# A change to a kernel

A Trainium2 kernel in raw Bass. Each change is traced through the code before it is run; then its result is given, and at the end why.

## The inputs

From the reference program:

~~~python
kernel_name = 'mk_adaln_d2_jaxref_r8_2ec0ef'
~~~

The reference program's inputs, by name, type and shape:

~~~text
L0_attn_x: float32 [8, 256, 512]
L0_attn_A_log: float32 [512, 16]
L0_attn_D: float32 [512]
L0_attn_x_proj_w: float32 [48, 512]
L0_attn_dt_proj_w: float32 [512, 16]
L0_attn_dt_proj_b: float32 [512]
L0_ffn_Wg: float32 [1376, 512]
L0_ffn_Wu: float32 [1376, 512]
L0_ffn_Wd: float32 [512, 1376]
L0_ffn_ag: float32 [1376]
L0_ffn_au: float32 [1376]
L0_ffn_ad: float32 [512]
L0_c: float32 [8, 512]
L0_wmod: float32 [512, 3072]
L1_attn_wq: float32 [512, 512]
L1_attn_wk: float32 [512, 512]
L1_attn_wv: float32 [512, 512]
L1_attn_wo: float32 [512, 512]
L1_ffn_w12: float32 [1024, 512]
L1_ffn_b12: float32 [1024]
L1_ffn_w3: float32 [512, 512]
L1_ffn_b3: float32 [512]
L1_c: float32 [8, 512]
L1_wmod: float32 [512, 3072]
~~~

## The kernel

This version passes the check below. Parts that the changes do not touch are left out, as marked.

~~~python
from contextlib import ExitStack
import numpy as np
from concourse import mybir
F32 = mybir.dt.float32
F32R = mybir.dt.float32r
BF16 = mybir.dt.bfloat16
I32 = mybir.dt.int32
ALU = mybir.AluOpType
ACT = mybir.ActivationFunctionType
AX = mybir.AxisListType
NB, T, D = 8, 256, 512
P = 128
KT = D // P
TT = T // P
NS, DTR = 16, 16
XPR = DTR + 2 * NS
INTER = 1376
MI = (INTER + P - 1) // P
LAST = INTER - (MI - 1) * P
GU = 2 * INTER
W0C = KT * GU + MI * D
EPS = 1e-5
HALF = 2
DR, WR, GR, HR = 2, 3, 2, 3
W0S = 2048
NH = NS // HALF
H, HD = 32, 16
# ... lines 28 to 34 stand in the diff
            ("wmod", 4), ("w0", 4), ("wmod", 5)] + [("w0", j) for j in range(5, W0N)]
SA, CA, GA, SB, CB, GB = range(6)
class Signal:
    def __init__(self, nc, ctx, name, per, ahead=0):
        self.sem = ctx.enter_context(nc.semaphore(name))
        self.per, self.ahead = per, ahead
    def at(self, b, k, back=0):
        return b * self.per + (self.ahead + k - back * self.per)
def wait(eng, signal, b, k):
    eng.wait_ge(signal.sem, signal.at(b, k))
def before(eng, signal, b, k):
    if not (isinstance(b, int) and b == 0):
        eng.wait_ge(signal.sem, signal.at(b, k, back=1))
def program(nc, io, out):
    scratch = lambda n, s: nc.dram_tensor(n, s, F32, kind="Internal").ap()
    scr = {
# ... lines 51 to 55 left out
        "qk": scratch("s_qk", (2, 2, D, T)),
    }
    with ExitStack() as ctx:
        w0 = ctx.enter_context(nc.sbuf_tensor("w0", [P, W0C], F32R))
        flag = ctx.enter_context(nc.sbuf_tensor("flag", [1, 1], I32))
        prologue(nc, io, scr, w0, flag)
        whole_weights(nc, io, scr, w0, flag)
        layer0(nc, io, scr, w0, flag)
    layer1(nc, io, scr, out)
def prologue(nc, io, scr, w0, flag):
    with ExitStack() as ctx:
        sb = lambda n, s, d=F32: ctx.enter_context(nc.sbuf_tensor(n, s, d))
        sem = lambda n: ctx.enter_context(nc.semaphore(n))
        wm = sb("wm", [P, 4, KT, 2 * D])
        raw = sb("raw", [P, 3, W0S])
# ... lines 71 to 82 left out
        pr = ctx.enter_context(nc.psum_tensor("pr", [P, 6, D], F32))
        pc = ctx.enter_context(nc.psum_tensor("pc", [P, 24, NB], F32))
        px = ctx.enter_context(nc.psum_tensor("px", [P, D], F32))
# ... lines 86 to 88 left out
        silu_c, rows_ps, rows_sb, cols_ps, cols_sb, step, stored = (
            sem(n) for n in ("silu_c", "rows_ps", "rows_sb", "cols_ps", "cols_sb", "mod_step", "stored"))
        rounded, compared, counted, sum_ps, flagged = (
            sem(n) for n in ("rounded", "compared", "counted", "sum_ps", "flagged"))
        block = ctx.enter_context(nc.Block())
        w0_cols = lambda j: slice(W0S * j, min(W0S * (j + 1), W0C))
        w0_len = lambda j: min(W0S, W0C - W0S * j)
        @block.sync
        def _(sp):
            sp.dma_start(cT[:], io["cT"]).then_inc(c_in, 16)
            sp.dma_start(ident[:], io["ident"]).then_inc(c_in, 16)
            def wmod(j):
                if j >= 4:
                    sp.wait_ge(rows_ps, j - 3)
                l, g = j // 3, j % 3
                sp.dma_start(wm[:, j % 4], io[f"wmod{l}"][:, :, g * 2 * D:(g + 1) * 2 * D]
                             ).then_inc(wm_in[j % 4], 16)
            def weights(j):
                if j >= 3:
                    sp.wait_ge(compared, j - 2)
                sp.dma_start(raw[:, j % 3, 0:w0_len(j)], io["w0"][:, w0_cols(j)]).then_inc(raw_in[j % 3], 16)
            for what, j in ARRIVALS:
                (wmod if what == "wmod" else weights)(j)
                if (what, j) == ("wmod", 2):
                    sp.dma_start(adr[:], io["ad"].partition_broadcast(NB)).then_inc(v_in, 16)
                    sp.dma_start(b3r[:], io["b3"].partition_broadcast(NB)).then_inc(v_in, 16)
            for l in range(2):
                sp.wait_ge(rows_sb, 6 * (l + 1))
                if l == 0:
                    sp.dma_start(scr["rows"][0], gated[:, 0]).then_inc(stored, 16)
                else:
                    sp.dma_start(scr["rows"][1], rows[:, 1, GA]).then_inc(stored, 16)
                    sp.dma_start(scr["rows"][2], rows[:, 1, GB]).then_inc(stored, 16)
                    sp.dma_start(scr["rows"][3], gated[:, 1]).then_inc(stored, 16)
                sp.wait_ge(cols_sb, l + 1)
                sp.dma_start(scr["cols"][l].rearrange("b p c -> p b c"), cols[:, l]).then_inc(stored, 16)
            sp.wait_ge(stored, 16 * 6)
        @block.scalar
        def _(act):
            act.wait_ge(c_in, 32)
            act.activation(scT[:], cT[:], ACT.Silu).then_inc(silu_c, 1)
            for j in range(W0N):
                act.wait_ge(raw_in[j % 3], 16 * (j // 3 + 1))
                act.copy(w0[:, w0_cols(j)], raw[:, j % 3, 0:w0_len(j)]).then_inc(rounded, 1)
        @block.tensor
        def _(pe):
            pe.wait_ge(c_in, 32)
            pe.wait_ge(silu_c, 1)
            for j in range(6):
                l = j // 3
                pe.wait_ge(wm_in[j % 4], 16 * (j // 4 + 1))
                if j >= 3:
                    pe.wait_ge(rows_sb, 2 * (j - 2))
                for g in range(2):
                    for k in range(KT):
                        ins = pe.matmul(pr[0:NB, 2 * (j % 3) + g, :], scT[:, l, k, :],
                                        wm[:, j % 4, k, g * D:(g + 1) * D], start=(k == 0), stop=(k == KT - 1))
                ins.then_inc(rows_ps, 1)
                if j % 3 == 2:
                    pe.wait_ge(rows_sb, 6 * (l + 1))
                    if l == 1:
                        pe.wait_ge(cols_sb, 1)
                    for m in range(24):
                        ins = pe.transpose(pc[:, m, :], rows[:, l, m // KT, (m % KT) * P:(m % KT + 1) * P],
                                           ident[0:NB, 0:NB])
                    ins.then_inc(cols_ps, 1)
            pe.wait_ge(counted, 3)
            pe.matmul(px[0:1, 0:1], inexact[:, W0N:W0N + 1], ones[:], start=True, stop=True).then_inc(sum_ps, 1)
        @block.vector
        def _(dve):
# ... lines 159 to 191 left out
            def check(j):
                dve.wait_ge(rounded, j + 1)
                src = raw[:, j % 3, 0:w0_len(j)]
# ... lines 195 to 204 left out
def whole_weights(nc, io, scr, w0, flag):
    with ExitStack() as ctx:
        copied = ctx.enter_context(nc.semaphore("w0_copied"))
        block = ctx.enter_context(nc.Block())
        @block.sync
        def _(sp):
            with sp.register("sp_inexact") as reg:
                sp.reg_load(reg, flag[0:1, 0:1])
                n_inexact = sp.snap(reg)
                with sp.If(n_inexact != 0):
                    sp.dma_start(scr["w0"], io["w0"]).then_inc(copied, 16)
                    sp.wait_ge(copied, 16)
                    sp.dma_start(w0[:].bitcast(F32), scr["w0"]).then_inc(copied, 16)
                    sp.wait_ge(copied, 32)
def layer0(nc, io, scr, w0, flag):
    with ExitStack() as ctx:
        sb = lambda n, s, d=F32: ctx.enter_context(nc.sbuf_tensor("l0_" + n, s, d))
        S = lambda n, per, ahead=0: Signal(nc, ctx, "l0_" + n, per, ahead)
# ... lines 223 to 257 left out
        xr = sb("xr", [P, TT, D])
        h2 = xr[:].rearrange("p a (c t) -> p (a c) t", c=2)
        x1 = sb("x1", [P, TT, D])
# ... lines 261 to 268 left out
        tp = ctx.enter_context(nc.psum_tensor("tp", [P, TT, D], F32))
        ys = ctx.enter_context(nc.psum_tensor("ys", [P, KT, T], F32))
        gu = ctx.enter_context(nc.psum_tensor("gu", [P, GR, 2, T], F32))
        op = ctx.enter_context(nc.psum_tensor("op", [P, TT, D], F32))
# ... lines 273 to 307 left out
        block = ctx.enter_context(nc.Block())
        late = MI - 2
        tiles_of = [([], []), ([], []), ([], [0]), ([1], [2]), ([3], [4]), ([5], [6]), ([7], []), ([8], [])]
        inputs = (("stats1", 0), ("norm1", 1), ("features", 2), ("proj", 3), ("z", 3), ("softplus", 4), ("log", 5), ("dt", 6), ("first", 7))
        def body(bo, bs, bf, bp, part):
            for c in range(CH):
                if bs is not None:
                    part("scan", bs, c)
                if c == 0:
                    if bo is not None:
                        part("keep", bo, 0)
                    if bf is not None:
                        part("gate", bf, 0)
                if c == 1 and bf is not None:
                    part("norm2", bf, 0)
                if c < 2 and bo is not None:
                    part("inner", bo, late + c)
                if c == 2 and bo is not None:
                    part("out", bo, 0)
                if bf is not None:
                    for m in tiles_of[c][0]:
                        part("inner", bf, m)
                if bs is not None:
                    part("after", bs, c)
                if c == 1 and bo is not None:
                    part("last", bo, 0)
                if bf is not None:
                    if c == 0:
                        part("x1", bf, 0)
                    if c == 1:
                        part("h2", bf, 0)
                    for m in tiles_of[c][1]:
                        part("inner", bf, m)
                if bp is not None:
                    for name, at in inputs:
                        if at == c:
                            part(name, bp, 0)
        def whole(eng, part):
            for name, at in inputs:
                part(name, 0, 0)
            body(None, 0, None, 1, part)
            body(None, 1, 0, 2, part)
            with eng.Fori(2, NB - 1) as b:
                body(b - 2, b, b - 1, b + 1, part)
            body(NB - 3, NB - 1, NB - 2, None, part)
            body(NB - 2, None, NB - 1, None, part)
            body(NB - 1, None, None, None, part)
        @block.sync
        def _(sp):
            for t, s in ((xpw, "xpw"), (dtw, "dtw"), (vecs, "vecs"), (A, "A_log"), (ident, "ident")):
                sp.dma_start(t[:], io[s]).then_inc(const_in.sem, 16)
            for s in (x2_out, *bc_in):
                sp.sem_inc(s.sem, s.ahead)
            def broadcast_bc(b, h):
                before(sp, w_ready, b, (h + 1) * KT)
                for t, o in ((Bb, 0), (Cb, NS)):
                    sp.dma_start(t[:, h].rearrange("p n t -> p (n t)"),
                                 scr["bc"][o + h * NH:o + (h + 1) * NH, :]
                                 .rearrange("n t -> (n t)").partition_broadcast(P)
                                 ).then_inc(bc_in[h].sem, 16)
            def part(step, b, i):
                if step == "stats1":
                    before(sp, dt_ready, b, 1)
                    sp.dma_start(xa[:], io["x"][b].rearrange("(t p) d -> p t d", p=P)
                                 ).then_inc(xa_in.sem, 16)
                    before(sp, h_ready, b, 1)
                    sp.dma_start(colA[:], scr["cols"][0, b]).then_inc(colA_in.sem, 16)
                elif step == "proj":
                    wait(sp, xp_ready, b, 1)
                    before(sp, bc_in[1], b, 32)
                    sp.dma_start(scr["bc"], xp[DTR:XPR, :]).then_inc(bc_out.sem, 16)
                    wait(sp, bc_out, b, 16)
                    broadcast_bc(b, 0)
                elif step == "scan" and i == 0:
                    broadcast_bc(b, 1)
                elif step == "inner" and i == 1:
                    sp.wait_ge(x2_ready.sem, x2_ready.at(b, 0))
                    sp.dma_start(rowG[:], scr["rows"][0, b].partition_broadcast(P)
                                 ).then_inc(rowG_in.sem, 16)
                elif step == "after" and i == 2:
                    before(sp, h2_ready, b, 1)
                    sp.dma_start(xr[:], io["x"][b].rearrange("(t p) d -> p t d", p=P)
                                 ).then_inc(xr_in.sem, 16)
                    before(sp, h2f_ready, b, 1)
                    sp.dma_start(colB[:], scr["cols"][0, b]).then_inc(colB_in.sem, 16)
                elif step == "out":
                    wait(sp, x2_ready, b, 1)
                    sp.dma_start(scr["x2"][b].rearrange("(t p) d -> p t d", p=P), xo[:]
                                 ).then_inc(x2_out.sem, 16)
            whole(sp, part)
            sp.wait_ge(x2_out.sem, x2_out.at(NB - 1, 16))
        @block.gpsimd
        def _(pool):
# ... lines 401 to 410 left out
            def low(b, m):
                r, s = rows_of(m), m % HR
                wait(pool, hhh_ready, b, m + 1)
                pool.tensor_tensor(hhl[0:r, s], hh[0:r, s], hhh[0:r, s].bitcast(F32),
                                   ALU.subtract).then_inc(hhl_ready.sem, 1)
            def part(step, b, i):
                if step == "stats1":
                    rsqrt(b, 0, mv1, ve1, rs1)
                elif step == "x1":
                    rsqrt(b, 1, mv2, ve2, rs2)
                elif step == "h2":
                    wait(pool, h2f_ready, b, 1)
                    pool.tensor_tensor(h2l[:], h2, h2h[:].bitcast(F32), ALU.subtract).then_inc(h2_ready.sem, 1)
                elif step == "after" and i == 2:
                    before(pool, yT_ps, b, 1)
                    wait(pool, colB_in, b, 16)
                    before(pool, yd_ready, b, 1)
                    pool.tensor_tensor(gD[:], vecs[:, KT:2 * KT], colB[:, GA * KT:(GA + 1) * KT], ALU.mult
                                       ).then_inc(gD_ready.sem, 1)
                    wait(pool, gD_ready, b, 1)
                    pool.tensor_tensor(yt[:], hT[:], gD[:].unsqueeze(2).broadcast_to([P, KT, T]), ALU.mult
                                       ).then_inc(yd_ready.sem, 1)
                elif step == "log":
                    wait(pool, um_ready, b, 1)
                    pool.tensor_tensor(e[:], e[:], u[:], ALU.subtract).then_inc(c_ready.sem, 1)
                    wait(pool, c_ready, b, 1)
                    pool.tensor_tensor(zr[:], zr[:], e[:], ALU.add).then_inc(zc_ready.sem, 1)
                elif step == "inner" and i > 0:
                    low(b, i - 1)
                elif step == "last":
                    low(b, MI - 1)
            whole(pool, part)
        @block.scalar
        def _(act):
# ... lines 445 to 458 left out
            def high(b, m):
# ... lines 460 to 462 left out
                act.copy(hhh[0:r, s], hh[0:r, s]).then_inc(hhh_ready.sem, 1)
            def part(step, b, i):
                if step == "features":
# ... lines 466 to 474 left out
                elif step == "proj":
# ... lines 476 to 478 left out
                    act.copy(xp[:], tp[0:XPR, 0, 0:T]).then_inc(xp_ready.sem, 1)
# ... lines 480 to 492 left out
                elif step == "keep":
                    wait(act, x1_ready, b, 1)
                    act.wait_ge(x2_out.sem, x2_out.at(b, 0))
                    act.copy(xo[:], x1[:]).then_inc(kept.sem, 1)
# ... lines 497 to 501 left out
                elif step == "first":
# ... lines 503 to 515 left out
                elif step == "inner":
# ... lines 517 to 521 left out
                    if i > 0:
                        high(b, i - 1)
                elif step == "last":
                    high(b, MI - 1)
            whole(act, part)
        @block.vector
        def _(dve):
# ... lines 529 to 537 left out
            def stats(b, j, src, bn, mv):
# ... lines 539 to 545 left out
            def normalise(b, j, out, src, mv, rs):
                wait(dve, rs_ready[j], b, 1)
                for t in range(TT):
                    ins = dve.tensor_scalar(out[:, t], src[:, t], mv[:, t, 0:1], rs[:, t:t + 1],
                                            ALU.subtract, ALU.mult)
# ... lines 551 to 561 left out
            def part(step, b, i):
                if step == "stats1":
                    wait(dve, xa_in, b, 16)
                    stats(b, 0, xa, bn1, mv1)
                elif step == "norm1":
# ... lines 567 to 578 left out
                elif step == "first":
# ... lines 580 to 601 left out
                elif step == "x1":
# ... lines 603 to 605 left out
                    dve.tensor_tensor(x1[:], xr[:], tp[:], ALU.add).then_inc(x1_ready.sem, 1)
                    wait(dve, x1_ready, b, 1)
                    stats(b, 1, x1, bn2, mv2)
                elif step == "norm2":
                    normalise(b, 1, xr, x1, mv2, rs2)
# ... lines 611 to 628 left out
        @block.tensor
        def _(pe):
# ... lines 631 to 649 left out
            def gate_up(b, m, exact):
# ... lines 651 to 654 left out
                for g in range(2):
                    for k in range(KT):
                        a = k * GU + g * INTER + m * P
                        for part_, last in ((h2h, False), (h2l, k == KT - 1)):
                            wk = w0[:, a:a + r] if exact else w0f[:, a:a + r]
                            hk = part_[:, k] if exact else part_[:, k].bitcast(F32)
                            ins = pe.matmul(gu[0:r, s, g, :], wk, hk, start=(k == 0 and part_ is h2h), stop=last)
                ins.then_inc(gu_ps.sem, 1)
            def project_down(b, m, exact):
# ... lines 664 to 668 left out
                for t in range(TT):
                    ts = slice(t * P, (t + 1) * P)
# ... lines 671 to 678 left out
            def parts(exact):
                def part(step, b, i):
                    if step == "features":
                        wait(pe, xn_ready[0], b, 1)
                        before(pe, z_ready, b, 1)
                        if not (isinstance(b, int) and b < 2):
                            pe.wait_ge(h2f_ready.sem, h2f_ready.at(b, 1, back=2))
                        to_features(xa).then_inc(lnT_ps[0].sem, 1)
                    elif step == "proj":
# ... lines 688 to 698 left out
                    elif step == "gate":
                        sum_states(b, CH - 1)
                        wait(pe, yt_ready, b, 1)
                        wait(pe, z_ready, b, 1 if isinstance(b, int) and b == NB - 1 else 2)
# ... lines 703 to 706 left out
                    elif step == "norm2":
                        wait(pe, xn_ready[1], b, 1)
                        wait(pe, x1_ready, b, 1)
                        to_features(xr).then_inc(lnT_ps[1].sem, 1)
                    elif step == "inner":
                        if i == 0:
                            gate_up(b, 0, exact)
                        if i + 1 < MI:
                            gate_up(b, i + 1, exact)
                        if i >= 2:
                            project_down(b, i - 2, exact)
                    elif step == "last":
                        project_down(b, MI - 2, exact)
                        project_down(b, MI - 1, exact)
                return part
            with pe.register("n_inexact") as reg:
                pe.reg_load(reg, flag[0:1, 0:1])
                n_inexact = pe.snap(reg)
                with pe.If(n_inexact == 0):
# ... lines 726 to 761 stand in the diff
        identb = sb("identb", [P, P], BF16)
        maskb = sb("maskb", [P, P], BF16)
        cs = sb("cs", [P, 2, 2, T])
        b12 = sb("b12", [P, 2 * KT])
        eps = sb("eps", [P, TT])
        mhalf = sb("mhalf", [P, TT])
        one = sb("one", [P, 1])
        scrap = sb("scrap", [P, 1])
        bn = [sb(f"bn{j}", [P, TT, 6]) for j in (1, 2)]
        mv = [sb(f"mv{j}", [P, TT, 2]) for j in (1, 2)]
        ve = [sb(f"ve{j}", [P, TT]) for j in (1, 2)]
        rs = [sb(f"rs{j}", [P, TT]) for j in (1, 2)]
        xa = sb("xa", [P, TT, D])
# ... lines 775 to 778 left out
        raw = work[:, 0:4 * T].rearrange("p (s f t) -> p s f t", s=2, f=2)
        xsin = work[:, 4 * T:8 * T].rearrange("p (s f t) -> p s f t", s=2, f=2)
        rph, rpl = sb("rph", [P, 2, 2, T], F32R), sb("rpl", [P, 2, 2, T], F32R)
        V = sb("V", [P, TT, HP, 3 * HD])
        Qs, Ks = sb("Qs", [P, HP, T], F32R), sb("Ks", [P, HP, T], F32R)
        Pm = work[:].rearrange("p (s r n) -> p s r n", s=PR, r=2)
        PT = sb("PT", [P, TS, 3 * P])
        nm = sb("nm", [P, TT, H])
        sums, rec = sb("sums", [P, TT, H]), sb("rec", [P, TT, H])
        h2h, h2l = sb("h2h", [P, KT, T], F32R), sb("h2l", [P, KT, T], F32R)
        ath, atl = h2h, h2l
        xr = sb("xr", [P, TT, D])
        colB = sb("colB", [P, 24])
        x1 = sb("x1", [P, TT, D])
        fh = sb("fh", [P, 2, T])
# ... lines 794 to 805 stand in the diff
        qs_in, ks_in = S("qs_in", 16 * 6), S("ks_in", 16 * 6)
        out_done = S("out_done", 16, ahead=16)
        bn_done, var_ready = [S(f"bn_done{j}", TT) for j in (1, 2)], [S(f"var_ready{j}", 1) for j in (1, 2)]
        ve_ready, rs_ready = [S(f"ve_ready{j}", 1) for j in (1, 2)], [S(f"rs_ready{j}", 1) for j in (1, 2)]
        xn_ready, lnT_ps = [S(f"xn_ready{j}", 1) for j in (1, 2)], [S(f"lnT_ps{j}", 1) for j in (1, 2)]
        hf_ready, h_ready = S("hf_ready", 1), S("h_ready", 1)
        qk_ps, raw_ready = S("qk_ps", 2 * KT), S("raw_ready", KT)
        sin_ready, cos_ready = S("sin_ready", KT), S("cos_ready", KT)
        rp_ready, rph_ready, rpl_ready = S("rp_ready", KT), S("rph_ready", KT), S("rpl_ready", KT)
        v_ps, v_ready = S("v_ps", 1), S("v_ready", 1)
        s_ps, max_ready, exp_ready = S("s_ps", HP), S("max_ready", HP), S("exp_ready", HP)
        rec_ready, p_ready = S("rec_ready", HP), S("p_ready", HP)
        pT_ps, pT_ready = S("pT_ps", H), S("pT_ready", H)
# ... lines 819 to 825 left out
        block = ctx.enter_context(nc.Block())
        by_side = lambda c: HD ** -0.5 if c < KT // 2 else 1.0
        def body(b, n, part):
            if b is not None:
                for g in range(HP + PR + 1):
                    part("attend", b, g)
                    if g == 0 and n is not None:
                        part("fetch", n, 0)
                    if g == 0 and not (isinstance(b, int) and b == 0):
                        part("down", b - 1, 0)
                    if g == 2:
                        if not (isinstance(b, int) and b == 0):
                            part("out", b - 1, 0)
                        part("load", b, 0)
                    if n is not None and g == 6:
                        part("stats", n, 0)
# ... lines 842 to 852 stand in the diff
            for i in range(2 * KT):
                if n is not None:
                    part("qk", n, i)
                if i == 0 and b is not None:
                    part("xnorm", b, 0)
                if i == 5 and b is not None:
                    part("norm2", b, 0)
                if i == 3 and b is not None:
                    part("h2", b, 0)
                    part("h2_low", b, 0)
            if n is not None:
                part("v", n, 0)
# ... lines 865 to 872 stand in the diff
            body(NB - 1, None, part)
            part("down", NB - 1, 0)
            part("out", NB - 1, 0)
        @block.sync
        def _(sp):
# ... lines 878 to 883 stand in the diff
                stack, arrived = ((Qs, qs_in), (Ks, ks_in))[w]
                before(sp, pv_done, b, H)
                for j in range(3):
                    p0 = 64 * par + HD * j
                    part_ = (j == 2, j == 1)[w]
                    sp.dma_start(stack[p0:p0 + HD].bitcast(F32).rearrange("d g t -> d (g t)"),
                                 scr["qk"][w, int(part_)].rearrange("(d r g) t -> r d (g t)", r=2, d=HD)[par]
                                 ).then_inc(arrived.sem, 16)
            def part(step, b, i):
                if step == "fetch":
                    before(sp, lnT_ps[0], b, 1)
# ... lines 895 to 902 stand in the diff
                    sp.dma_start(rowF[:, 1], scr["rows"][3, b].partition_broadcast(P)).then_inc(rowF1_in.sem, 16)
                elif step == "norm2":
                    wait(sp, oa_ready, b, 1)
                    sp.dma_start(rowF[:, 0], scr["rows"][2, b].partition_broadcast(P)).then_inc(rowF0_in.sem, 16)
                elif step == "qk" and i % 2 == 1:
                    c, s = i // 2, i // 2 % 2
                    w, m = c // 2, c % 2
                    wait(sp, rph_ready, b, c + 1)
                    wait(sp, rpl_ready, b, c + 1)
                    for j, t in enumerate((rph, rpl)):
                        sp.dma_start(scr["qk"][w, j].rearrange("(f m p) t -> m p f t", f=2, p=P)[m],
                                     t[:, s].bitcast(F32)).then_inc(rp_out[s].sem, 16)
                    if c == 2:
                        stacked(b, 0, 0)
                    elif c == 3:
                        stacked(b, 0, 1)
                        stacked(b, 1, 0)
                        stacked(b, 1, 1)
                elif step == "out":
                    wait(sp, xo_ready, b, 1)
                    sp.dma_start(out[b].rearrange("(t p) d -> p t d", p=P), x1[:]).then_inc(out_done.sem, 16)
            loop(sp, part)
            sp.wait_ge(out_done.sem, out_done.at(NB - 1, 16))
        @block.gpsimd
        def _(pool):
# ... lines 928 to 937 left out
            def low(out_, full, high, ready, need, b, k):
                wait(pool, need, b, k)
                pool.tensor_tensor(out_, full, high.bitcast(F32), ALU.subtract).then_inc(ready.sem, 1)
            def part(step, b, i):
                if step == "stats":
                    rsqrt(b, 0)
                elif step == "features":
                    low(hl[:], hf[:], hh[:], h_ready, hf_ready, b, 1)
                elif step == "qk" and i % 2 == 1:
                    c, s = i // 2, i // 2 % 2
                    wait(pool, sin_ready, b, c + 1)
                    pool.tensor_tensor(raw[:, s], raw[:, s], cs[:, c % 2, 0].unsqueeze(1).broadcast_to([P, 2, T]),
                                       ALU.mult).then_inc(cos_ready.sem, 1)
                elif step == "attend" and 1 <= i <= HP:
                    g = i - 1
                    wait(pool, rec_ready, b, g + 1)
                    for q in range(TT):
                        p = Pm[:, g % PR, :, q * P:(1 + 2 * q) * P]
                        ins = pool.tensor_tensor(p, p, rec[:, q, 2 * g:2 * g + 2].unsqueeze(2)
                                                 .broadcast_to([P, 2, (1 + q) * P]), ALU.mult)
                    ins.then_inc(p_ready.sem, 1)
                elif step == "proj":
                    rsqrt(b, 1)
                elif step == "inner" and i == 1:
                    low(fhl[:, 1], fh[:, 1], fhh[:, 1], fhl_ready, fhh_ready, b, 2)
                    wait(pool, rowF1_in, b, 16)
                    wait(pool, xn_ready[1], b, 1)
                    pool.tensor_tensor(x1[:], x1[:], rowF[:, 1].unsqueeze(1).broadcast_to([P, TT, D]),
                                       ALU.add).then_inc(x1b_ready.sem, 1)
                elif step == "inner":
                    low(fhl[:, i % 2], fh[:, i % 2], fhh[:, i % 2], fhl_ready, fhh_ready, b, i + 1)
            loop(pool, part)
        @block.scalar
        def _(act):
            act.wait_ge(const_in.sem, 64)
            act.copy(identb[:], ident[:]).then_inc(set_up.sem, 1)
            act.copy(maskb[:], work[:, 0:P]).then_inc(set_up.sem, 1)
            act.wait_ge(set_up.sem, 6)
            def modulated(src, full, high, col, s, c, ready):
                for k in range(KT):
                    for out_ in (full, high):
                        ins = act.activation(out_[:, k], src[:, k], ACT.Identity,
                                             bias=col[:, s * KT + k:s * KT + k + 1],
                                             scale=col[:, c * KT + k:c * KT + k + 1])
                ins.then_inc(ready.sem, 1)
            def rotated_high(b, c):
                s = c % 2
                if c >= 2:
                    wait(act, rp_out[s], b, 32)
                else:
                    before(act, rp_out[s], b, 64)
                wait(act, rp_ready, b, c + 1)
                act.activation(rph[:, s], raw[:, s], ACT.Copy, scale=by_side(c)).then_inc(rph_ready.sem, 1)
            def inner_high(b, i):
                if i >= 2:
                    wait(act, fdown, b, i - 1)
# ... lines 994 to 1000 stand in the diff
                elif step == "qk" and i % 2 == 1:
                    c, s = i // 2, i // 2 % 2
                    if c >= 2:
                        wait(act, rpl_ready, b, c - 1)
                    elif c == 0:
                        before(act, pT_ps, b, H)
                    wait(act, qk_ps, b, i + 1)
                    act.copy(raw[:, s], bank[:, (i - 1) % 4:(i - 1) % 4 + 2, 0:T]).then_inc(raw_ready.sem, 1)
                    if c > 0:
                        rotated_high(b, c - 1)
                    if c == KT - 1:
                        rotated_high(b, c)
                elif step == "v":
                    wait(act, v_ps, b, 1)
                    before(act, pv_done, b, H)
                    for r in range(2):
                        ins = act.copy(V[:, :, :, 2 * HD * r:2 * HD * r + HD],
# ... lines 1018 to 1033 left out
                elif step == "split":
                    wait(act, pv_done, b, H)
                    act.copy(ath[:], attT).then_inc(ath_ready.sem, 1)
# ... lines 1037 to 1051 left out
        @block.vector
        def _(dve):
            dve.wait_ge(const_in.sem, 64)
            dve.wait_ge(set_up.sem, 6)
            def stats(b, j, src):
# ... lines 1057 to 1059 left out
                dve.tensor_copy(scrap[:], mhalf[:, 0:1])
                for t in range(TT):
                    ins = dve.bn_aggr(mv[j][:, t], bn[j][:, t])
                ins.then_inc(var_ready[j].sem, 1)
            def normalise(b, j, out_, src):
                wait(dve, rs_ready[j], b, 1)
                for t in range(TT):
                    ins = dve.tensor_scalar(out_[:, t], src[:, t], mv[j][:, t, 0:1], rs[j][:, t:t + 1],
                                            ALU.subtract, ALU.mult)
                ins.then_inc(xn_ready[j].sem, 1)
            def rotated_low(b, c):
                s = c % 2
                wait(dve, rph_ready, b, c + 1)
# ... lines 1073 to 1079 stand in the diff
                    normalise(b, 0, xa, xa)
                elif step == "qk" and i % 2 == 1:
                    c, s = i // 2, i // 2 % 2
                    wait(dve, raw_ready, b, c + 1)
                    dve.tensor_tensor(xsin[:, s], raw[:, s], cs[:, c % 2, 1].unsqueeze(1).broadcast_to([P, 2, T]),
                                      ALU.mult).then_inc(sin_ready.sem, 1)
                    if c > 0:
                        rotated_low(b, c - 1)
                    wait(dve, cos_ready, b, c + 1)
                    dve.tensor_tensor(raw[:, s, 0], raw[:, s, 0], xsin[:, s, 1], ALU.subtract)
                    dve.tensor_tensor(raw[:, s, 1], raw[:, s, 1], xsin[:, s, 0], ALU.add).then_inc(rp_ready.sem, 1)
                    if c == KT - 1:
                        rotated_low(b, c)
                elif step == "attend":
# ... lines 1094 to 1105 left out
                    if PR <= i < HP + PR:
                        for r in range(2):
# ... lines 1108 to 1111 left out
                            dve.tensor_copy(PT[:, h % TS], tp[:, r, 0:3 * P]).then_inc(pT_ready.sem, 1)
                elif step == "split":
                    wait(dve, ath_ready, b, 1)
                    dve.tensor_tensor(atl[:], attT, ath[:].bitcast(F32), ALU.subtract).then_inc(atl_ready.sem, 1)
                elif step == "proj":
# ... lines 1117 to 1119 left out
                    dve.tensor_tensor(x1[:], tp[:], rowA.unsqueeze(1).broadcast_to([P, TT, D]),
# ... lines 1121 to 1123 left out
                    dve.tensor_tensor(x1[:], x1[:], xr[:], ALU.add).then_inc(x1_ready.sem, 1)
                    wait(dve, x1_ready, b, 1)
                    stats(b, 1, x1)
                elif step == "xnorm":
                    normalise(b, 1, xr, x1)
                elif step == "h2_low":
                    wait(dve, h2f_ready, b, 1)
                    dve.tensor_tensor(h2l[:], hf[:], h2h[:].bitcast(F32), ALU.subtract).then_inc(h2_ready.sem, 1)
# ... lines 1132 to 1136 left out
                elif step == "out":
# ... lines 1138 to 1140 left out
                    dve.tensor_tensor(xr[:], pv[:], rowF[:, 0].unsqueeze(1).broadcast_to([P, TT, D]),
# ... lines 1142 to 1144 left out
                    dve.tensor_tensor(x1[:], x1[:], xr[:], ALU.add).then_inc(xo_ready.sem, 1)
            loop(dve, part)
        @block.tensor
        def _(pe):
            pe.wait_ge(set_up.sem, 6)
            pe.sem_inc(pv_done.sem, pv_done.ahead)
            def split3(out_, a_h, a_l, b_h, b_l, first, last):
                pe.matmul(out_, a_h, b_h, start=first, stop=False)
# ... lines 1153 to 1159 left out
            def project(out_, th, tl, j):
                for t in range(TT):
                    ts = slice(t * P, (t + 1) * P)
                    for k in range(KT):
                        a = wcol(j, k)
                        ins = split3(out_[:, t, :], th[:, k, ts], tl[:, k, ts], wh[:, a:a + D], wl[:, a:a + D],
                                     k == 0, k == KT - 1)
                return ins
            def scores(b, g):
# ... lines 1169 to 1173 left out
                for r in range(2):
                    o, ps = bank[:, 2 * (g % 2) + r, :], slice(64 * r, 64 * r + 3 * HD)
# ... lines 1176 to 1192 left out
            def values(b, g):
# ... lines 1194 to 1197 left out
                for r in range(2):
                    v = V[:, :, g, HD * r:HD * r + 2 * HD]
                    h = 2 * g + r
                    wait(pe, pT_ready, b, h + 1)
                    pe.matmul(o, v[:, 0, :], PT[:, h % TS, 0:T], start=(r == 0), stop=False, skip_group_check=True)
                    ins = pe.matmul(o[:, P:T], v[:, 1, :], PT[:, h % TS, T:3 * P], start=False, stop=(r == 1),
                                    skip_group_check=True)
                    ins.then_inc(pv_done.sem, 1)
            def inner_down(b, i):
                wait(pe, fhl_ready, b, i + 1)
                if i == 0 and not (isinstance(b, int) and b == NB - 1):
                    wait(pe, v_ready, b + 1, 1)
                for t in range(TT):
                    ts, a = slice(t * P, (t + 1) * P), wcol(4, i)
                    ins = split3(pv[:, t, :], fhh[:, i % 2, ts], fhl[:, i % 2, ts], wh[:, a:a + D], wl[:, a:a + D],
# ... lines 1213 to 1218 stand in the diff
                            before(pe, fh_ready, b, 2 * i + 2)
                            if isinstance(b, int) and b == 0:
                                wait(pe, raw_ready, b, KT)
                        if i == 0:
                            before(pe, h2f_ready, b, 1)
                        scores(b, i)
                    if PR <= i < HP + PR:
                        transposed(b, i - PR)
                    if i > PR:
                        values(b, i - PR - 1)
                elif step == "features":
                    wait(pe, xn_ready[0], b, 1)
                    before(pe, exp_ready, b, HP)
                    to_features(hT_ps, xa).then_inc(lnT_ps[0].sem, 1)
                elif step == "proj":
# ... lines 1234 to 1236 left out
                elif step == "qk":
# ... lines 1238 to 1242 left out
                    for k in range(KT):
                        a = wcol(w, k) + m * P
                        ins = split3(bank[:, s, 0:T], wh[:, a:a + P], wl[:, a:a + P], hh[:, k], hl[:, k],
                                     k == 0, k == KT - 1)
                    ins.then_inc(qk_ps.sem, 1)
                elif step == "norm2":
                    wait(pe, xn_ready[1], b, 1)
                    to_features(tpT, xr).then_inc(lnT_ps[1].sem, 1)
# ... lines 1251 to 1253 left out
                elif step == "inner":
                    if i == 0:
                        wait(pe, h2_ready, b, 1)
                    if not (isinstance(b, int) and b == NB - 1):
                        wait(pe, raw_ready, b + 1, (KT + i) // 2 + 1)
                    for g in range(2):
                        for k in range(KT):
                            a = w12col(k) + g * D + i * P
                            ins = split3(bank[:, i, g * T:(g + 1) * T], wh[:, a:a + P], wl[:, a:a + P],
# ... lines 1263 to 1271 left out
def kernel(**inputs):
# ... lines 1273 to 1289 left out
    arrays = {
# ... lines 1291 to 1303 left out
        "w1": f(np.concatenate([tiles(w).reshape(P, -1) for w in
# ... lines 1305 to 1311 left out
    io = {n: nc.dram_tensor("in_" + n, a.shape, F32, kind="ExternalInput").ap() for n, a in arrays.items()}
    out = nc.dram_tensor("out", (NB, T, D), F32, kind="ExternalOutput").ap()
    program(nc, io, out)
    r = run(nc, [{"in_" + n: a for n, a in arrays.items()}], core_ids=[0])
    return r.results[0]["out"]
~~~

## The check

Each version is built for the chip and then run in the instruction-level simulator with its race detector on. The run must end, and the outputs must be finite and agree with the reference within bounds. A version can fail by a data race, a semaphore race, a deadlock, NaN or inf, wrong values, a read of memory that it has not written, or a refusal by the build. The simulator fills memory that was never written with NaN and refuses most reads of bytes that still belong to an earlier tile.

## Change 1, to the kernel above

~~~diff
--- before.py
+++ after.py
@@ -28,7 +28,8 @@
 HP = H // 2
 PR, TS = 3, 4
 W1C = 5 * KT * D + KT * 2 * D
-W1S = 2048
+W1S = 1024
+W1N = W1C // W1S
 CH = HALF * KT
 W0N = (W0C + W0S - 1) // W0S
 ARRIVALS = [("wmod", 0), ("wmod", 1), ("wmod", 2), ("w0", 0), ("w0", 1), ("w0", 2), ("wmod", 3), ("w0", 3),
@@ -726,36 +727,11 @@
                     whole(pe, parts(True))
                 with pe.Else():
                     whole(pe, parts(False))
-def layer1_weights(nc, io, wh, wl):
-    with ExitStack() as ctx:
-        N = (W1C + W1S - 1) // W1S
-        raw = ctx.enter_context(nc.sbuf_tensor("w1raw", [P, 3, W1S], F32))
-        arrived = [ctx.enter_context(nc.semaphore(f"w1_arrived{j}")) for j in range(3)]
-        high, low = (ctx.enter_context(nc.semaphore(n)) for n in ("w1_high", "w1_low"))
-        block = ctx.enter_context(nc.Block())
-        @block.sync
-        def _(sp):
-            for j in range(N):
-                if j >= 3:
-                    sp.wait_ge(low, j - 2)
-                sp.dma_start(raw[:, j % 3], io["w1"][:, j * W1S:(j + 1) * W1S]).then_inc(arrived[j % 3], 16)
-        @block.scalar
-        def _(act):
-            for j in range(N):
-                act.wait_ge(arrived[j % 3], 16 * (j // 3 + 1))
-                act.copy(wh[:, j * W1S:(j + 1) * W1S], raw[:, j % 3]).then_inc(high, 1)
-        @block.vector
-        def _(dve):
-            for j in range(N):
-                dve.wait_ge(high, j + 1)
-                a = slice(j * W1S, (j + 1) * W1S)
-                dve.tensor_tensor(wl[:, a], raw[:, j % 3], wh[:, a].bitcast(F32), ALU.subtract).then_inc(low, 1)
 def layer1(nc, io, scr, out):
     with ExitStack() as ctx:
         sb = lambda n, s, d=F32: ctx.enter_context(nc.sbuf_tensor("l1_" + n, s, d))
         S = lambda n, per, ahead=0: Signal(nc, ctx, "l1_" + n, per, ahead)
         wh, wl = sb("wh", [P, W1C], F32R), sb("wl", [P, W1C], F32R)
-        layer1_weights(nc, io, wh, wl)
         wcol = lambda j, k: j * KT * D + k * D
         w12col = lambda k: 5 * KT * D + k * 2 * D
         ident = sb("ident", [P, P])
@@ -794,12 +770,16 @@
         fhh, fhl = sb("fhh", [P, 2, T], F32R), sb("fhl", [P, 2, T], F32R)
         rowF = sb("rowF", [P, 2, D])
         rowA = rowF[:, 0]
+        chunk = [t.rearrange("p a b -> p (a b)")[:, 0:W1S] for t in (PT[:], xr[:], x1[:], rowF[:])]
+        WS = len(chunk)
         bank = ctx.enter_context(nc.psum_tensor("l1_bank", [P, 4, D], F32))
         tp = ctx.enter_context(nc.psum_tensor("l1_tp", [P, TT, D], F32))
         pv = ctx.enter_context(nc.psum_tensor("l1_pv", [P, TT, D], F32))
         feat = lambda t: t.rearrange("p a (c t) -> p (a c) t", c=2)
         hT_ps, tpT, attT = feat(bank[:, 2:4]), feat(tp[:]), feat(pv[:])
         const_in, set_up = S("const_in", 0), S("set_up", 0)
+        w1_in = [S(f"w1_in{j}", 0) for j in range(WS)]
+        w1_high, w1_low = S("w1_high", 0), S("w1_low", 0)
         xa_in, colA_in, xr_in, colB_in = S("xa_in", 16), S("colA_in", 16), S("xr_in", 16), S("colB_in", 16)
         rowA_in, rowF0_in, rowF1_in = S("rowA_in", 16), S("rowF0_in", 16), S("rowF1_in", 16)
         rp_out = [S(f"rp_out{j}", 16 * KT) for j in range(2)]
@@ -842,11 +822,7 @@
                     if n is not None and g == 8:
                         part("norm1", n, 0)
                 part("split", b, 0)
-            elif n is not None:
-                part("fetch", n, 0)
-                part("stats", n, 0)
-                part("norm1", n, 0)
-            if n is not None:
+            if b is not None and n is not None:
                 part("features", n, 0)
             if b is not None:
                 part("proj", b, 0)
@@ -865,8 +841,18 @@
             if b is not None:
                 for m in range(KT):
                     part("inner", b, m)
+        def first(part):
+            for step in ("fetch", 0, 1, "stats", 2, 3, "norm1", 4, "features", 5, ("qk", 0), 6, ("qk", 1), 7,
+                         ("qk", 2), 8, 9, ("qk", 3), 10, 11, ("qk", 4), 12, 13, ("qk", 5), ("qk", 6), ("qk", 7),
+                         "v"):
+                if isinstance(step, int):
+                    part("weights", 0, step)
+                elif isinstance(step, tuple):
+                    part(step[0], 0, step[1])
+                else:
+                    part(step, 0, 0)
         def loop(eng, part):
-            body(None, 0, part)
+            first(part)
             body(0, 1, part)
             with eng.Fori(1, NB - 1) as b:
                 body(b, b + 1, part)
@@ -878,6 +864,10 @@
             for t, s in ((ident[:], "ident"), (work[:, 0:P], "mask"), (cs[:], "cs"), (b12[:], "b12")):
                 sp.dma_start(t, io[s]).then_inc(const_in.sem, 16)
             sp.sem_inc(out_done.sem, out_done.ahead)
+            def weights(j):
+                if j >= WS:
+                    sp.wait_ge(w1_low.sem, j + 1 - WS)
+                sp.dma_start(chunk[j % WS], io["w1"][:, j * W1S:(j + 1) * W1S]).then_inc(w1_in[j % WS].sem, 16)
             def stacked(b, w, par):
                 for s in range(2):
                     wait(sp, rp_out[s], b, 32 * (w + 1))
@@ -895,8 +885,15 @@
                     sp.dma_start(xa[:], scr["x2"][b].rearrange("(t p) d -> p t d", p=P)).then_inc(xa_in.sem, 16)
                     before(sp, hf_ready, b, 1)
                     sp.dma_start(colA[:], scr["cols"][1, b]).then_inc(colA_in.sem, 16)
+                elif step == "weights":
+                    for j in range(WS - 1) if i == 0 else ():
+                        weights(j)
+                    if i + WS - 1 < W1N:
+                        weights(i + WS - 1)
                 elif step == "load":
                     before(sp, xo_ready, b, 1)
+                    if isinstance(b, int) and b == 0:
+                        sp.wait_ge(w1_low.sem, W1N)
                     sp.dma_start(xr[:], scr["x2"][b].rearrange("(t p) d -> p t d", p=P)).then_inc(xr_in.sem, 16)
                     sp.dma_start(colB[:], scr["cols"][1, b]).then_inc(colB_in.sem, 16)
                     sp.dma_start(rowA, scr["rows"][1, b].partition_broadcast(P)).then_inc(rowA_in.sem, 16)
@@ -994,7 +991,10 @@
                 wait(act, fh_ready, b, i + 1)
                 act.copy(fhh[:, i % 2], fh[:, i % 2]).then_inc(fhh_ready.sem, 1)
             def part(step, b, i):
-                if step == "features":
+                if step == "weights":
+                    act.wait_ge(w1_in[i % WS].sem, 16 * (i // WS + 1))
+                    act.copy(wh[:, i * W1S:(i + 1) * W1S], chunk[i % WS]).then_inc(w1_high.sem, 1)
+                elif step == "features":
                     wait(act, colA_in, b, 16)
                     wait(act, lnT_ps[0], b, 1)
                     modulated(hT_ps, hf, hh, colA, SA, CA, hf_ready)
@@ -1073,7 +1073,12 @@
                 dve.scalar_tensor_tensor(rpl[:, s], raw[:, s], by_side(c), rph[:, s].bitcast(F32),
                                          ALU.mult, ALU.subtract).then_inc(rpl_ready.sem, 1)
             def part(step, b, i):
-                if step == "stats":
+                if step == "weights":
+                    dve.wait_ge(w1_high.sem, i + 1)
+                    a = slice(i * W1S, (i + 1) * W1S)
+                    dve.tensor_tensor(wl[:, a], chunk[i % WS], wh[:, a].bitcast(F32), ALU.subtract
+                                      ).then_inc(w1_low.sem, 1)
+                elif step == "stats":
                     wait(dve, xa_in, b, 16)
                     stats(b, 0, xa)
                 elif step == "norm1":
@@ -1213,6 +1218,13 @@
                                  i == 0, i == KT - 1)
                 ins.then_inc(fdown.sem, 1)
             def part(step, b, i):
+                if isinstance(b, int) and b == 0:
+                    if step == "qk" and i % KT == 0:
+                        pe.wait_ge(w1_low.sem, (i // KT + 1) * KT * D // W1S)
+                    elif step == "v":
+                        pe.wait_ge(w1_low.sem, 3 * KT * D // W1S)
+                    elif step == "proj":
+                        pe.wait_ge(w1_low.sem, W1N)
                 if step == "attend":
                     if i < HP:
                         if i < 2:
~~~

### Trace

1. The hunks, in order.
   - Constants: `W1S` goes from 2048 to 1024, and `W1N = W1C // W1S` is new.
   - `layer1_weights` and its call are removed, taking with them the `w1raw` ring of three slots, `w1_arrived`, `w1_high`, `w1_low` and their block.
   - `chunk` holds views of `PT`, `xr`, `x1` and `rowF`, with `WS = len(chunk)`. There are new signals `w1_in[0..3]`, `w1_high` and `w1_low`.
   - `body` loses its branch for `b is None`. `first` is a new opening sequence that mixes "weights" steps with fetch, stats, norm1, features, qk and v.
   - sync gets `weights(j)`, a "weights" step, and a wait in "load" for b = 0.
   - scalar gets a "weights" copy into `wh`, and vector a "weights" subtract into `wl`.
   - tensor gets waits on `w1_low` before qk 0, qk 4, v and proj of batch 0.

2. Sizes. `W1C = 5*4*512 + 4*1024 = 14336`, and 14336 / 1024 = 14 exactly, so `W1N` = 14 with no tail. `PT` has 4*384 = 1536 elements per partition, while `xr`, `x1` and `rowF` have 2*512 = 1024 each. `[:, 0:W1S]` therefore fits in all four. All are F32 tensors in SBUF, legal for the DMA, the scalar copy and the vector subtract. The 24 KiB `w1raw` is gone, so space does not grow.

3. Does the ring overwrite a chunk still in use? `weights(j)` waits `w1_low >= j + 1 - WS`. For j = 4 that is 1, for j = 9 it is 6, and for j = 13 it is 10. Slot j % 4 last held chunk j - 4, whose subtract raises `w1_low` to j - 3, the same number. The subtract itself waited `w1_high >= i + 1`, so the scalar read has also finished. Each `w1_in[j % 4]` has one DMA in flight, because the next in that slot follows the previous chunk's consumption. The scalar wait is `16 * (i // WS + 1)`: 16 for chunk 0, 48 for chunk 9, 64 for chunk 13. The full count means landed data, as the Trainium skill's DMA page requires. No overwrite here.

4. Does tensor read a weight early? qk 0 waits `1*4*512//1024 = 2` (columns 0 to 2047), qk 4 waits 4, v waits 6 and proj waits 14. These counts cover projection blocks 0, 1, 2 and everything. `w1_low` follows `w1_high` through the vector wait, so `wh` is covered too. The addressing lines of qk that choose `w` are left out; the sync code's `w = c // 2` agrees with i // 4.

5. Do the borrowed buffers meet their normal owners too soon? `xr`, `rowA` and `rowF[:, 1]` are filled by the "load" DMAs, which wait `w1_low >= 14` for b = 0. `PT` and `x1` are written by vector instructions in body(0), after batch 0's own chunk subtracts and behind vector's wait on `cos_ready` in qk 5, which pool raises only after waiting for the `sin_ready` that vector raises behind those subtracts; the scalar reads came earlier through `w1_high`. These close.

6. Which chunk has sync issued at each point? Step 0 issues 0, 1, 2 and then 3. Step i issues chunk i + 3: step 6 issues 9, step 9 issues 12 and step 10 issues 13. Steps 11 to 13 issue none, since 11 + 3 = 14 is not below 14. Sync handles the qk steps in the same sequence, and those contain waits. Can such a wait hold back a chunk its own producer needs?

7. First trip, sync at qk 1 (c = 0): `wait(sp, rph_ready, b, c + 1)` needs 1. Scalar runs `rotated_high(b, c - 1)` only `if c > 0`, so `rph` of side 0 comes in scalar's qk 3. Before that step scalar must pass weights 7, 8 and 9. Sync, having passed step 6, has already issued chunk 9; its reuse wait, `w1_low >= 6`, needs only chunk 5's subtract. Vector also reaches its qk 3 after weights 9, and gives `rpl_ready` = 1 there. Tensor's qk 0 to 3 need only `w1_low` of 2. Vector's qk 1 needs `raw_ready` and `cos_ready`, produced by scalar's and pool's qk 1. So sync passes qk 1 with no chunk to spare.

8. Next trip, sync at qk 3 (c = 1). It has passed steps 7, 8 and 9 and issued chunks 10, 11 and 12. The wait is now `rph_ready >= 2`, since `at(0, 2)` with no `ahead` is 2. Scalar's increments are: one in qk 3 from `rotated_high(b, 0)`, one in qk 5 from `rotated_high(b, 1)`, and two in qk 7, because of `if c == KT - 1`. The second therefore comes in qk 5.

9. Scalar's order after qk 3 is `10, 11, ("qk", 4), 12, 13, ("qk", 5)`. Weights 10, 11 and 12 are issued and can be copied. Weights 13 waits `w1_in[1] >= 64`, from chunks 1, 5, 9 and 13. With three of them arrived the value is 48. The fourth DMA is issued by sync at step 10, which stands after `("qk", 3)` in the same list.

10. Is there another producer that breaks the circle? Only `weights(j)` on sync increments `w1_in`. Only `rotated_high` increments `rph_ready` in the printed lines, and scalar issues in program order, so qk 5 cannot pass the blocked weights 13. Vector is held too: its weights 13 waits `w1_high >= 14`, so `rpl_ready` stays at 1. The cycle is sync qk 3 → scalar qk 5 → scalar weights 13 → sync step 10 → sync qk 3. It has no dependence on timing.

11. Removed waits: the old block ended before layer 1's main block began, ordering all weights ahead of tensor. Step 4's new waits replace that. Tensor's proj wait for 14 would never be met either, as `w1_low` stops at 13.

12. Weighing: slot reuse, weight readiness and borrowed buffers close by their waits. The cycle of steps 8 to 10 is met on every schedule during batch 0's opening of layer 1, before any layer 1 output is written. The forecast is that the run never ends: sync waits for `rph_ready` 2 while scalar waits for chunk 13.

Verdict before the run: it deadlocks (chance of passing: 3 in 100).

### Result

The version deadlocked.

~~~text
DeadlockException: Deadlock detected!
simulate(): machine quiescent with 30 timeline(s) still parked — deadlock:
  core 0 I-5309: parked on SemWait { wait: SyncWait { sync_type: semaphore, id: 221, ant_name: Some("l1_rph_ready"), wait_mode: sem_ge_imm, wait_value: Some(2), wait_reg: None }, receive_overhead_ns: 0 }
  core 0 I-5545: parked on SemWait { wait: SyncWait { sync_type: semaphore, id: 218, ant_name: Some("l1_sin_ready"), wait_mode: sem_ge_imm, wait_value: Some(3), wait_reg: None }, receive_overhead_ns: 35 }
  core 0 I-5879: parked on SemWait { wait: SyncWait { sync_type: semaphore, id: 185, ant_name: Some("l1_w1_in1"), wait_mode: sem_ge_imm, wait_value: Some(64), wait_reg: None }, receive_overhead_ns: 8 }
[cut]
~~~

## Trying a fix

Steps 8 to 10 found it: the parked wait on `l1_rph_ready` for 2 is sync's qk 3, and the one on `l1_w1_in1` for 64 is scalar's weights 13. `l1_sin_ready` for 3, pool's qk 5, follows from it. The message is cut. Step 13 belongs behind `("qk", 5)`.

~~~diff
--- before.py
+++ after.py
@@ -844,5 +844,5 @@
         def first(part):
             for step in ("fetch", 0, 1, "stats", 2, 3, "norm1", 4, "features", 5, ("qk", 0), 6, ("qk", 1), 7,
-                         ("qk", 2), 8, 9, ("qk", 3), 10, 11, ("qk", 4), 12, 13, ("qk", 5), ("qk", 6), ("qk", 7),
+                         ("qk", 2), 8, 9, ("qk", 3), 10, 11, ("qk", 4), 12, ("qk", 5), 13, ("qk", 6), ("qk", 7),
                          "v"):
                 if isinstance(step, int):
~~~

Scalar's qk 5 now needs chunks only up to 12, which sync issued before its qk 3. Sync then reaches step 10 and issues chunk 13, whose `w1_low` wait for 10 is already reachable; scalar's qk 7, which sync's qk 5 needs, follows it. Sync's qk 1 still needs only chunk 9. No buffer or count changes. The remaining risk is a race over `PT` or `x1` in left-out lines, hidden by the deadlock. Chance of passing: 88 in 100.

The patched version passed the check.

The pass confirms that the order `12, ("qk", 5), 13` ends the circle, and the race over `PT` or `x1` that the forecast feared did not appear in this run; the patched version was not run on a chip. The patch cures the fault, drops no wait and keeps the overlap of loading with batch 0. Scalar and vector merely take chunk 13 after qk 5. No other printed place needs the same mend.

## Why change 1 failed

The rule comes from the code: each engine takes its list in order, so no wait that sync meets before it issues a chunk may need a producer that stands behind that chunk's consumption. Before the change `layer1_weights` ran in a block of its own, whose sync code held no rotation waits. A chip would be harmed too, since the Trainium skill's "Debugging Trainium Hangs" page names an unsatisfiable set of semaphore waits as a cause of hangs. On a chip: not run.

The trace in hindsight. The forecast of a deadlock was right, and steps 8 to 10 decided it.

Step 5 is incomplete: "`PT` and `x1` are written by vector instructions", yet gpsimd also writes `x1` in its "inner" step at i == 1, after waiting `xn_ready[1]`. Its claim about all writers of `PT` and `x1` rests partly on left-out lines, and step 4 said the same of qk addressing.

The second consequence, in step 11, that `w1_low` stops at 13, was the same cycle; the repaired order lets it reach 14. The patched version's pass supports the slot-reuse and readiness waits in the simulator only.

To carry over. Where one step list drives several engines and a loader runs a few chunks ahead, find for each chunk the list position that issues its DMA, and check that no wait sync meets before it needs a producer standing after the consumption of that chunk; here a rotation's high part appears only in the next odd qk step, except the last one, which qk 7 makes itself.
